# A change to a kernel

A Trainium2 kernel in Tile. Each change is traced through the code before it is run; then its result is given, and at the end why.

## The inputs

From the reference program:

~~~python
kernel_name = 'mk_adj_resnorm_d2_adj_64_78966a'
def setup_inputs(seed: int = 0):
    np.random.seed(seed)
    _w = jnp.asarray
    def _rec_inputs():
        import jax
        import jax.numpy as jnp
        _gk = jax.random.key(seed)
        x = -0.0005207 + 1.001 * jax.random.normal(jax.random.fold_in(_gk, 1), (16, 1024, 64), jnp.float32)
        _a = jax.random.bernoulli(jax.random.fold_in(_gk, 2), 0.00390625, (16, 1024, 1024))
        _a = jnp.logical_or(_a, jnp.swapaxes(_a, -1, -2))
        _a = jnp.logical_or(_a, jnp.eye(1024, dtype=bool))
        adj = _a.astype(jnp.int32)
        return x, adj
    x, adj = _rec_inputs()
    def _L0_gnn_setup():
        import jax, jax.numpy as jnp
        import numpy as np
        B, M, D, H, NBT = (256, 128, 64, 8, 5)
        NEG_SLOPE = 0.2
        key = jax.random.key(seed)
        ks = jax.random.split(key, 10)
        s = 1.0 / np.sqrt(D)
        sp = 1.0 / np.sqrt(D * H)
        return {'atom_embeddings': jax.random.normal(ks[0], (B, M, D), dtype=jnp.float32), 'edges': jax.random.randint(ks[1], (B, M, M), 0, NBT, dtype=jnp.int32), 'Wq': jax.random.normal(ks[2], (D, D * H), dtype=jnp.float32) * s, 'bq': jnp.zeros((D * H,), dtype=jnp.float32), 'Wk': jax.random.normal(ks[3], (D, D * H), dtype=jnp.float32) * s, 'bk': jnp.zeros((D * H,), dtype=jnp.float32), 'Wv': jax.random.normal(ks[4], (D, D * H), dtype=jnp.float32) * s, 'bv': jnp.zeros((D * H,), dtype=jnp.float32), 'edge_bias': jax.random.normal(ks[5], (NBT, H), dtype=jnp.float32) * 0.1, 'Wp': jax.random.normal(ks[6], (D * H, D), dtype=jnp.float32) * sp, 'bp': jnp.zeros((D,), dtype=jnp.float32)}
    _L0_gnn_all = _L0_gnn_setup()
    _L0_gnn_in = {k: v for k, v in _L0_gnn_all.items() if k in ('Wq', 'bq', 'Wk', 'bk', 'Wv', 'bv', 'edge_bias', 'Wp', 'bp', )}
    del _L0_gnn_all
    def _L1_gnn_setup():
        import jax, jax.numpy as jnp
        import numpy as np
        ALPHA = 0.2
        NEG_INF = -9000000000000000.0
        key = jax.random.key(seed)
        ks = jax.random.split(key, 6)
        B, N, F_IN, F_OUT = (4, 1024, 64, 64)
        h = jax.random.normal(ks[0], (B, N, F_IN), dtype=jnp.float32)
        adj = jax.random.randint(ks[1], (B, N, N), 0, 2, dtype=jnp.int32)
        lin_w = jax.random.normal(ks[2], (F_OUT, F_IN), dtype=jnp.float32) * (1.0 / np.sqrt(F_IN))
        lin_b = jax.random.normal(ks[3], (F_OUT,), dtype=jnp.float32) * 0.02
        W_w = jax.random.normal(ks[4], (F_OUT, 2 * F_OUT), dtype=jnp.float32) * (1.0 / np.sqrt(2 * F_OUT))
        a = jax.random.normal(ks[5], (F_OUT, 1), dtype=jnp.float32) * (1.414 / np.sqrt(F_OUT))
        return {'h': h, 'adj': adj, 'lin_w': lin_w, 'lin_b': lin_b, 'W_w': W_w, 'a': a}
    _L1_gnn_all = _L1_gnn_setup()
    _L1_gnn_in = {k: v for k, v in _L1_gnn_all.items() if k in ('lin_w', 'lin_b', 'W_w', 'a', )}
    del _L1_gnn_all
    return {
        "x": x,
        "adj": adj,
        "L0_gnn_Wq": _L0_gnn_in["Wq"],
        "L0_gnn_bq": _L0_gnn_in["bq"],
        "L0_gnn_Wk": _L0_gnn_in["Wk"],
        "L0_gnn_bk": _L0_gnn_in["bk"],
        "L0_gnn_Wv": _L0_gnn_in["Wv"],
        "L0_gnn_bv": _L0_gnn_in["bv"],
        "L0_gnn_edge_bias": _L0_gnn_in["edge_bias"],
        "L0_gnn_Wp": _L0_gnn_in["Wp"],
        "L0_gnn_bp": _L0_gnn_in["bp"],
        "L1_gnn_lin_w": _L1_gnn_in["lin_w"],
        "L1_gnn_lin_b": _L1_gnn_in["lin_b"],
        "L1_gnn_W_w": _L1_gnn_in["W_w"],
        "L1_gnn_a": _L1_gnn_in["a"],
    }
~~~

## The kernel

This version passes the check below. Parts that the changes do not touch are left out, as marked.

~~~python
from contextlib import ExitStack
import concourse.bass as bass
import concourse.tile as tile
from concourse import mybir
from concourse.bass import ds, ts
from concourse.masks import make_identity
from concourse._compat import with_exitstack
F32 = mybir.dt.float32
I32 = mybir.dt.int32
AF = mybir.ActivationFunctionType
ALU = mybir.AluOpType
NEG = -(2.0**100)
SLOPE = 0.2
EPS = 1e-5
GR = 8
SEG = 256
WIN = 34
CAP2 = 60
# ... lines 19 to 27 left out
):
    nc = tc.nc
    B, N, D = x.shape
    H = edge_bias.shape[1]
    HD = H * D
    P = 128
    NT = N // P
# ... lines 35 to 38 left out
    cst = ctx.enter_context(tc.tile_pool(name="cst", bufs=1))
    dram = ctx.enter_context(tc.tile_pool(name="dram", bufs=2, space=bass.MemoryType.DRAM))
    fast = ExitStack()
    fst = fast.enter_context(tc.tile_pool(name="fst", bufs=1))
# ... lines 43 to 45 left out
    ident = cst.tile([P, P], F32, name="ident")
    make_identity(nc, ident)
    eps = cst.tile([P, 1], F32, name="eps")
# ... lines 49 to 51 left out
    def sub(n):
        return slice(n * D, n * D + D)
# ... lines 54 to 59 left out
    def halves(name, cols_):
        t = fst.tile([P] + cols_, F32, tag=name, name=name)
        nc.gpsimd.memset(t, 0.0)
        return t
# ... lines 64 to 66 left out
    def head_T(w, name):
        t = tmp.tile([P, NC, D], F32, tag=name, name=name)
        for c in range(NC):
            pw = bank(f"{name}_{c}")
            nc.tensor.transpose(pw[:, 0, 0:D], w[:, ts(c, P)], ident[0:D, 0:D])
            nc.vector.tensor_copy(t[:, c, :], pw[:, 0, 0:D])
        return t
    wqT, wkT, wvT = (head_T(w, n) for w, n in ((wq_l, "wqT"), (wk_l, "wkT"), (wv_l, "wvT")))
    def columns(b, name):
        t = tmp.tile([P, NC], F32, tag=name, name=name)
        nc.sync.dma_start(t, b.rearrange("(c p) -> p c", p=P))
        return t
    bq_c, bk_c, bv_c = (columns(b, n) for b, n in ((bq, "bq_c"), (bk, "bk_c"), (bv, "bv_c")))
    QS1 = 1.0 / float(D) ** 0.5
# ... lines 81 to 87 stand in the diff
        pw = bank(f"h_{h}")
        pc = bank(f"hc_{h}")
        for n in range(2):
            o = sub(n)
            nc.tensor.matmul(pw[o, 0, 0:D], wqT[r, c, :], wkT[r, c, :], start=True, stop=True)
            nc.tensor.matmul(pw[o, 1, 0:D], wvT[r, c, :], wp_l[r, c, :], start=True, stop=True)
            nc.tensor.matmul(pw[o, 2, 0:1], wkT[r, c, :], bq_c[r, c : c + 1], start=True, stop=True)
# ... lines 95 to 103 stand in the diff
    eb1 = tmp.tile([1, H], F32, name="eb1")
    nc.sync.dma_start(eb1, edge_bias[1:2, :])
    nc.vector.tensor_tensor(wc1, wc1, eb1, ALU.add)
    wc_row = tmp.tile([1, 2, H, GR], F32, name="wc_row")
    for n in range(2):
        nc.vector.tensor_copy(wc_row[:, n, :, :], wc1.unsqueeze(2).to_broadcast([1, H, GR]))
    wcb = fst.tile([P, 1], F32, name="wcb")
    pw = bank("wcb")
    nc.tensor.matmul(
        pw[:, 0, 0:1], wc_row.rearrange("o n h i -> o (n h i)"), ones[0:1, 0:1], start=True, stop=True
# ... lines 114 to 118 left out
    pw = bank("bpv")
# ... lines 120 to 132 left out
    pw = bank("ww")
# ... lines 134 to 137 left out
    lin2 = halves("lin2", [2, D])
    w1h = halves("w1h", [2, D])
    w2d = fst.tile([P, D], F32, name="w2d")
    pw = bank("lin")
# ... lines 142 to 146 left out
        for k, dst in enumerate((lin2[o, n, :], w1h[o, n, :], w2d[o, :])):
# ... lines 148 to 150 left out
    pw = bank("ub")
# ... lines 152 to 155 left out
    rows_b = fst.tile([P, 2, D], F32, name="rows_b")
    pw = bank("rows_b")
    nc.tensor.matmul(pw[:, 0, 0 : 2 * D], ones[0:1, :], ub_r.rearrange("o k d -> o (k d)"), start=True, stop=True)
    nc.vector.tensor_copy(rows_b.rearrange("p k d -> p (k d)"), pw[:, 0, 0 : 2 * D])
    NQ = D // GR
# ... lines 161 to 205 left out
    nc.gpsimd.iota(revc, [[-1, SEG]], base=SEG, channel_multiplier=0, allow_small_or_imprecise_dtypes=True)
    jrow = fst.tile([P, SEG // P], F32, name="jrow")
    nc.gpsimd.iota(jrow, [[-P, SEG // P]], base=SEG, channel_multiplier=-1, allow_small_or_imprecise_dtypes=True)
    bad = cst.tile([P, 1], F32, name="bad")
    nc.vector.memset(bad, 0.0)
    setup.close()
    CORNERS = ((0, 0), (1, 1), (0, 1), (1, 0))
    NG = N // GR
    NSEG = N // SEG
    SLOTS = P
    SHARE = 2 * WIN - CAP2
# ... lines 217 to 222 stand in the diff
    dbl = fast.enter_context(tc.tile_pool(name="g_dbl", bufs=2))
    sml = fast.enter_context(tc.tile_pool(name="g_sml", bufs=4))
    ps_g = fast.enter_context(tc.tile_pool(name="ps_g", bufs=2, space=bass.MemoryType.PSUM))
    ps_s = fast.enter_context(tc.tile_pool(name="ps_s0", bufs=1, space=bass.MemoryType.PSUM))
    ps_p = fast.enter_context(tc.tile_pool(name="ps_p", bufs=2, space=bass.MemoryType.PSUM))
    ps_z = fast.enter_context(tc.tile_pool(name="ps_z", bufs=1, space=bass.MemoryType.PSUM))
    def by_rows(ap, n):
        return ap[n * 512 : n * 512 + 512, :].rearrange("(t r) d -> r t d", r=D)
    def columns_T(ps, src):
        for t in range(NT):
            for n in range(2):
                nc.tensor.matmul(ps[sub(n), ts(t, D)], src[:, t, :], ident[:, sub(n)], start=True, stop=True)
    def rows_T(ps, src, w):
        for t in range(src.shape[1] // D):
            for n in range(2):
                nc.tensor.matmul(ps[sub(n), t, :], src[:, ts(t, D)], w(n), start=True, stop=True)
    def prepare(b, res):
        xs = dbl.tile([P, NT, D], F32, tag="xs", bufs=3, name=f"xs_{b}")
        dg = sml.tile([P, NT], I32, tag="dg", bufs=2, name=f"dg_{b}")
# ... lines 242 to 250 left out
        kb = per.tile([P, NSEG, SEG + 8 * (MULT - 1)], F32, tag="kb", name=f"kb_{b}")
        lst = per.tile([P, NSEG, KEPT], F32, tag="lst", name=f"lst_{b}")
        for hs in range(2):
            ab = per.tile([P, NT, 2, SEG], BF16, tag="ab", name=f"ab_{b}_{hs}")
            for T in range(NT):
                ad = dbl.tile([P, 2, SEG], I32, tag="ad", bufs=3, name=f"ad_{b}_{hs}_{T}")
                nc.sync.dma_start(
                    ad, adj[b, ts(T, P), :].rearrange("p (n c) -> p n c", n=2)[:, :, hs * SEG : hs * SEG + SEG]
                )
                nc.vector.tensor_scalar(ab[:, T, :, :], ad, 1.0 - TINY, 0.0, ALU.subtract, ALU.max)
                if T % 4 // 2 == hs:
# ... lines 262 to 274 stand in the diff
            )
# ... lines 276 to 282 stand in the diff
        nc.vector.tensor_scalar(flags[:, 4:8], lst[:, :, 0], 2.0**20, None, ALU.is_ge)
        k8, c8 = ints(8, "k8"), ints(8, "c8")
        nc.vector.tensor_copy(k8, lst[:, :, 0:8])
        nc.vector.tensor_scalar(c8, k8, KEY - 1, None, ALU.bitwise_and)
        left = ints(8, "left0")
        nc.vector.tensor_scalar(left, k8, SHIFT, None, ALU.logical_shift_right)
        for j in range(MULT):
            less = ints(8, f"left{j + 1}")
            nc.vector.tensor_scalar(less, left, -1.0, None, ALU.add)
            nc.vector.tensor_tensor(less, less, left, ALU.bitwise_and)
            nc.vector.tensor_scalar(less, less, -float(LAST), 0.0, ALU.add, ALU.max)
            nc.vector.tensor_tensor(left, left, less, ALU.subtract)
            dst = lst[:, :, 0:8] if j == 0 else kb[:, :, SEG + 8 * j - 8 : SEG + 8 * j]
# ... lines 296 to 302 stand in the diff
                nc.vector.max(lst[:, s, ts(r, 8)], src[:, s, :])
# ... lines 304 to 310 stand in the diff
        wv_ = win.rearrange("p (s a) k -> p s a k", a=2)
        nc.vector.tensor_copy(wv_[:, :, 0, :], lv[:, :, 0, 0:WIN])
        nc.vector.tensor_copy(wv_[:, :, 1, 0:SHARE], lv[:, :, 1, FIRST:WIN])
        nc.vector.tensor_copy(wv_[:, :, 1, SHARE:WIN], lv[:, :, 1, 0:FIRST])
        who = ints(WIN, "who")
        nc.vector.tensor_scalar(who, win, SHIFT, None, ALU.logical_shift_right)
        nc.vector.tensor_scalar(win, win, KEY - 1, None, ALU.bitwise_and)
        col = per.tile([P, NSEG, WIN], BF16, tag="col", name=f"col_{b}")
        nc.vector.scalar_tensor_tensor(col, who, 0.5, win, ALU.is_ge, ALU.mult)
        col_d = dram.tile([NT, NSEG, 2, NQ, WIN], BF16, tag="col_d", bufs=4, name=f"col_d_{b}")
        for n in range(2):
            for s in range(NSEG):
                nc.sync.dma_start(col_d[:, s, n], col[sub(n), s, :])
        hv = who.rearrange("p (s a) k -> p s a k", a=2)
        slot = per.tile([P, 2, CAP2], BF16, tag="slot", name=f"slot_{b}")
        nc.vector.tensor_copy(slot[:, :, 0:FIRST], hv[:, :, 0, 0:FIRST])
        nc.vector.tensor_tensor(slot[:, :, FIRST:WIN], hv[:, :, 0, FIRST:WIN], hv[:, :, 1, 0:SHARE], ALU.max)
        nc.vector.tensor_copy(slot[:, :, WIN:CAP2], hv[:, :, 1, SHARE:WIN])
        both = sml.tile([P, 2, SHARE], F32, tag="both", bufs=2, name=f"both_{b}")
        nc.vector.tensor_tensor(both, hv[:, :, 0, FIRST:WIN], hv[:, :, 1, 0:SHARE], ALU.min)
# ... lines 331 to 337 stand in the diff
                r = slice(D * n + GR * q, D * n + GR * q + GR)
                nc.sync.dma_start(
                    rows_s[r],
                    slot_d[sub(n), :].rearrange("(t q) k -> q t k", q=NQ)[q].unsqueeze(0)
                    .to_broadcast([GR, NT, 2 * CAP2]),
                )
        mask = dbl.tile([P, NT, SLOTS], BF16, tag="mask", bufs=4, name=f"mask_{b}")
        nc.vector.tensor_scalar(mask[:, :, 0 : 2 * CAP2], rows_s, code, NEG, ALU.not_equal, ALU.mult)
        dgf = sml.tile([P, NT], F32, tag="dgf", bufs=2, name=f"dgf_{b}")
# ... lines 347 to 358 left out
        res[b] = (xs, col_d, mask)
    def thirds(src, tag, nm):
        t3 = dbl.tile([P, 3, NT, D], BF16, tag=tag, bufs=3, name=f"{tag}_{nm}")
        rest = src
        less = per.tile([P, NT, D], F32, tag="less", name=f"less_{tag}_{nm}")
        for k in range(3):
            nc.gpsimd.tensor_copy(t3[:, k, :, :], rest)
            if k < 2:
# ... lines 367 to 457 stand in the diff
                for n in range(2):
                    nc.tensor.matmul(pq[sub(n), h, :], aqk[:, n, h, :], self.xT[:, ts(t, D)], start=True, stop=True)
            nc.vector.tensor_tensor(
                qp.rearrange("p q h i -> p h q i"), pq.rearrange("p h (q i) -> p h q i", i=GR),
# ... lines 462 to 468 stand in the diff
                for p in range(4):
                    for n, c_ in CORNERS:
                        q = 2 * p + c_
                        w, src = (
                            (rep_q[sub(n), q, :, :], self.mask[sub(n), t, :]) if k else (qp[sub(n), q, :, :], xg[sub(n), q, :])
                        )
                        nc.tensor.matmul(
# ... lines 476 to 507 stand in the diff
                    nc.tensor.transpose(pt[:, p, :], ls[:, p, :], ident)
                w = dbl.tile([P, 4, P], F32, tag="w", bufs=3, name=f"w_{nm}")
                nc.scalar.copy(w, pt)
                self.w[t].append(w)
        def attend(self, t):
            xn, w_ = self.xn.pop(t), self.w.pop(t)
            zz = ps_z.tile([P, NQ, D], F32, tag="z", name=f"z_{self.b}_{t}")
            for q in range(NQ):
                for n in range(2):
                    nc.tensor.matmul(
                        zz[sub(n), q, :], xn[:, q, sub(n)], w_[n][:, q // 2, sub(q % 2)], start=True, stop=True
                    )
            if t % 2 == 0:
                self.zT = dbl.tile([P, H, 2, NQ, GR], F32, tag="zT", bufs=1, name=f"zT_{self.b}_{t}")
            nc.scalar.copy(
# ... lines 523 to 528 stand in the diff
                    nc.tensor.matmul(
                        po[sub(c_), n, 0, :], wvp[sub(n), 2 * h + c_, :],
                        self.zT[sub(n), 2 * h + c_, :, :, :].rearrange("p o q i -> p (o q i)"),
                        start=(h == 0), stop=(h == H // 2 - 1),
                    )
# ... lines 534 to 563 stand in the diff
                for n in range(2):
# ... lines 565 to 571 stand in the diff
                ub, self.u[:, t, :].unsqueeze(1).to_broadcast([P, NQ, D]), in_q.unsqueeze(2).to_broadcast([P, NQ, D]),
                ALU.mult,
            )
# ... lines 575 to 581 stand in the diff
            for n, c_ in CORNERS:
                nc.tensor.matmul(
                    pz[sub(c_), n, :, :], w2d[sub(n), :],
                    xg[sub(n), :, :].rearrange("p (g c) k -> p c g k", c=2)[:, c_, :, :], start=True, stop=False,
                )
            for p in range(4):
                for n, c_ in CORNERS:
                    nc.tensor.matmul(
                        pz[sub(c_), n, p, :], ub[sub(n), 2 * p + c_, :], rw[sub(n), :], start=False, stop=(p == 3)
                    )
            self.r[t] = []
            for n in range(2):
                r = dbl.tile([P, 4, SLOTS], F32, tag="r", bufs=3, name=f"r_{self.b}_{t}_{n}")
# ... lines 595 to 605 stand in the diff
                    o = slice(32 * f, 32 * f + 32)
                    if k < 2:
# ... lines 608 to 626 stand in the diff
            xn, eT = self.xn.pop(t), self.e.pop(t)
            pa = ps_g.tile([P, D], F32, tag="g", name=f"pa_{nm}")
            for q in range(NQ):
                for n in range(2):
                    nc.tensor.matmul(
                        pa[sub(n), ts(q, GR)], xn[:, q, sub(n)], eT[:, D * n + GR * q : D * n + GR * q + GR],
                        start=True, stop=True,
                    )
# ... lines 635 to 647 stand in the diff
            y = per.tile([P, NT, D], F32, tag="y1", name=f"y1_{b}")
            ex = per.tile([P, NT, D], F32, tag="ex", name=f"ex_{b}")
# ... lines 650 to 705 stand in the diff
    nc.tensor.matmul(pbad[0:1, 0:1], bad, ones[:, 0:1], start=True, stop=True)
    nc.vector.tensor_copy(any_bad, pbad[0:1, 0:1])
    fast.close()
    def all_pairs(dcst, one, two, wide, rows, small, ps_s, ps_t, ps_o):
        w_aug = []
        for n, (w, b) in enumerate(((wq, bq), (wk, bk), (wv, bv))):
            t = dcst.tile([D + 1, HD], F32, name=f"w_aug{n}")
            nc.sync.dma_start(t[0:D, :], w)
            nc.sync.dma_start(t[D : D + 1, :], b.unsqueeze(0))
            w_aug.append(t)
# ... lines 716 to 727 left out
        pt = ps_t.tile([P, 4, P], F32, tag="t", name="pt_w")
# ... lines 729 to 747 left out
        lo = dcst.tile([P, H], F32, name="lo")
# ... lines 749 to 758 left out
        step = dcst.tile([P, H], F32, name="step")
# ... lines 760 to 772 left out
            t = one.tile([D + 1, N], F32, tag="xT", name=name)
# ... lines 774 to 780 left out
        def moments(mv, y, j, name):
            st = small.tile([P, 6], F32, tag="st", name=f"st_{name}")
            nc.vector.bn_stats(st, y[:, j, :])
            nc.vector.bn_aggr(mv[:, j, :], st)
        def normalise(dst, y, mv, name):
            sd = small.tile([P, NT], F32, tag="sd", name=f"sd_{name}")
            nc.scalar.activation(sd, mv[:, :, 1], AF.Sqrt, bias=eps)
            rs = small.tile([P, NT], F32, tag="rs", name=f"rs_{name}")
# ... lines 789 to 793 left out
        def transpose_into(dst, src, name):
            for c in range(NT // 4):
                pt = ps_t.tile([P, 4, P], F32, tag="t", name=f"pt_{name}_{c}")
# ... lines 797 to 802 left out
        def layer0(b, xs):
            xT = with_ones(xs, "xT0")
# ... lines 805 to 822 left out
            def kinds(T):
                oh = wide.tile([P, 4, N], F32, tag="wide", name=f"oh_{T}")
                for q in range(4):
                    ad = rows.tile([P, N], I32, tag="adj", bufs=3, name=f"ad_{T}_{q}")
                    src = adj[ds(b, 1), T * P + 32 * q : T * P + 32 * q + 32, :].rearrange("o p n -> (o p) n")
# ... lines 828 to 833 left out
            mv = one.tile([P, NT, 2], F32, tag="mv", name="mv0")
            pT, oT = {}, {}
            def scores(T, c):
# ... lines 837 to 852 left out
                ls, ms = [], []
                for r in range(2):
                    up = rows.tile([P, N], F32, tag="up", bufs=2, name=f"up_{T}_{c}_{r}")
                    nc.scalar.activation(
                        up, ss[r], AF.Relu, bias=base[:, 2 * c + r : 2 * c + r + 1],
                        scale=(1.0 - SLOPE) / SLOPE,
                    )
                    lr = rows.tile([P, N], F32, tag="lr", name=f"lr_{T}_{c}_{r}")
                    mx = small.tile([P, 1], F32, tag="mx", name=f"mx_{T}_{c}_{r}")
                    nc.vector.tensor_tensor_reduce(
                        out=lr, in0=ss[r], in1=up, op0=ALU.add, op1=ALU.max, scale=1.0, scalar=-3.0e38,
                        accum_out=mx,
                    )
                    nm = small.tile([P, 1], F32, tag="nm", name=f"nm_{T}_{c}_{r}")
# ... lines 867 to 870 left out
            def weights(T, c, ls, ms):
                for r in range(2):
                    sm = small.tile([P, 1], F32, tag="sm", name=f"sm_{T}_{c}_{r}")
                    nc.scalar.activation(ls[r], ls[r], AF.Exp, bias=ms[r], accum_out=sm)
                    rs = small.tile([P, 1], F32, tag="ri", name=f"ri_{T}_{c}_{r}")
                    nc.vector.reciprocal(rs, sm)
                    nc.vector.tensor_scalar(ls[r], ls[r], rs, None, ALU.mult)
            def attend(T, c, ls):
# ... lines 879 to 909 left out
            for g in range(NT // GI):
                for c in range(NC):
                    for it in range(GI):
                        T = g * GI + it
                        ls, ms = scores(T, c)
# ... lines 915 to 962 left out
                mx = small.tile([P, 1], F32, tag="mx", name=f"mx1_{T}")
# ... lines 964 to 967 left out
                ng = small.tile([P, 1], F32, tag="nm", name=f"nm1_{T}")
# ... lines 969 to 1013 left out
            mv = one.tile([P, NT, 2], F32, tag="mv", name="mv1")
# ... lines 1015 to 1032 left out
    with ExitStack() as st:
        pools = [
            st.enter_context(tc.tile_pool(name=n, bufs=k))
            for n, k in (("dcst", 1), ("one", 1), ("two", 2), ("wide", 3), ("rows", 4), ("small", 6))
        ]
        pools += [
            st.enter_context(tc.tile_pool(name=n, bufs=2, space=bass.MemoryType.PSUM))
# ... lines 1040 to 1056 left out
    arrays, args = {}, []
# ... lines 1058 to 1069 left out
~~~

## The check

Each version is built for the chip and then run in the instruction-level simulator with its race detector on. The run must end, and the outputs must be finite and agree with the reference within bounds. A version can fail by a data race, a semaphore race, a deadlock, NaN or inf, wrong values, a read of memory that it has not written, or a refusal by the build. The simulator fills memory that was never written with NaN and refuses most reads of bytes that still belong to an earlier tile. Tile gives a tile its slot at its first write; tiles of one tag take their slots in the order in which the code first writes them, while other ready work may be reordered; a deadlock over slots is found when the kernel is built. The race detector takes semaphore waits and drains, with what follows from them, as order. Queue order serves between TensorE's matmuls and transposes, except in the row-tile case below; on another engine it does not order a compute instruction's write after an earlier compute instruction's read, whatever the distance. It also counts as data races, when nothing orders them, two engines on one PSUM bank and 32-partition quadrant, reads included; two matmuls from different row tiles of one tiling mode into one bank and quadrant; and two Pool instructions in which different Q7 cores both read or both write the same 16 partitions, the cores being counted from each operand's start partition. A wait on an engine's compute instruction covers its earlier compute instructions. Most reads of SBUF or PSUM bytes last written under another tensor's name are refused, padding included.

## Change 1, to the kernel above

~~~diff
--- before.py
+++ after.py
@@ -81,7 +81,7 @@
     aqk = halves("aqk", [2, H, D])
     wvp = fst.tile([P, H, D], F32, name="wvp")
     qb = fst.tile([P, H], F32, name="qb")
-    wc16 = halves("wc16", [2, GR, 2, H, GR])
+    wc8 = halves("wc8", [GR, H, GR])
     wc1 = tmp.tile([1, H], F32, name="wc1")
     for h in range(H):
         c, r = h // 2, sub(h % 2)
@@ -95,9 +95,8 @@
             nc.tensor.matmul(pw[o, 3, 0:1], wqT[r, c, :], bk_c[r, c : c + 1], start=True, stop=True)
             nc.vector.tensor_scalar(aqk[o, n, h, :], pw[o, 0, 0:D], QS1, None, ALU.mult)
             nc.vector.tensor_copy(wvp[o, h, :], pw[o, 1, 0:D])
-            for c_ in range(2):
-                for i in range(GR):
-                    nc.vector.tensor_scalar(wc16[o, c_, i, c_, h, i : i + 1], pw[o, 3, 0:1], QS1, None, ALU.mult)
+            for i in range(GR):
+                nc.vector.tensor_scalar(wc8[o, i, h, i : i + 1], pw[o, 3, 0:1], QS1, None, ALU.mult)
         nc.vector.tensor_scalar(qb[:, h : h + 1], pw[:, 2, 0:1], QS1, None, ALU.mult)
         nc.tensor.matmul(pc[0:1, 0, 0:1], bq_c[r, c : c + 1], bk_c[r, c : c + 1], start=True, stop=True)
         nc.vector.tensor_scalar(wc1[:, h : h + 1], pc[0:1, 0, 0:1], QS1, None, ALU.mult)
@@ -217,6 +216,7 @@
     FIRST = WIN - SHARE
     KEY = 2 * SEG
     KEPT = 40
+    PIECES = 19
     MULT = 4
     XX = mybir.AxisListType.X
     per = fast.enter_context(tc.tile_pool(name="g_per", bufs=1))
@@ -262,13 +262,14 @@
                     own = ab[:, T, T // 4, ts(T % 2, P)]
                     nc.gpsimd.tensor_tensor(own, own, no_diag, ALU.mult)
                 if T % 2:
-                    yield
+                    yield 0
             pat = ps_g.tile([P, 2, SEG], F32, tag="g", name=f"pat_{b}_{hs}")
             for T in range(NT):
                 nc.tensor.matmul(
                     pat.rearrange("p a c -> p (a c)"), wz[:, P - NGT - NGT * T : 2 * P - NGT - NGT * T],
                     ab[:, T, :, :].rearrange("p n (t r) -> p t n r", r=D), start=(T == 0), stop=(T == NT - 1),
                 )
+            yield 0
             nc.vector.scalar_tensor_tensor(
                 ka[:, 2 * hs : 2 * hs + 2, 0:SEG], pat, float(KEY), revc.unsqueeze(1).to_broadcast([P, 2, SEG]),
                 ALU.mult, ALU.add,
@@ -276,7 +277,7 @@
             for s in range(2 * hs, 2 * hs + 2):
                 nc.vector.max(lst[:, s, 0:8], ka[:, s, 0:SEG])
                 nc.vector.match_replace(kb[:, s, 0:SEG], lst[:, s, 0:8], ka[:, s, 0:SEG], -1.0)
-            yield
+            yield 0
         def ints(n, name):
             return per.tile([P, NSEG, n], I32, tag=name, name=f"{name}_{b}")
         nc.vector.tensor_scalar(flags[:, 0:4], lst[:, :, 7], float(2 * LAST * KEY), None, ALU.is_ge)
@@ -296,7 +297,7 @@
             nc.vector.scalar_tensor_tensor(dst, left, float(KEY), c8, ALU.mult, ALU.add)
             left = less
         nc.vector.tensor_reduce(flags[:, 8:12], left, XX, ALU.max)
-        yield
+        yield 0
         src, dst = kb, ka
         for r in range(1, KEPT // 8):
             for s in range(NSEG):
@@ -304,7 +305,7 @@
                 if r < KEPT // 8 - 1:
                     nc.vector.match_replace(dst[:, s, :], lst[:, s, ts(r, 8)], src[:, s, :], -1.0)
             src, dst = dst, src
-            yield
+            yield 0
         nc.vector.tensor_scalar(flags[:, 12:16], lst[:, :, WIN], float(KEY), None, ALU.is_ge)
         win = ints(WIN, "win")
         lv = lst.rearrange("p (s a) k -> p s a k", a=2)
@@ -331,7 +332,7 @@
         nc.vector.tensor_reduce(flags[:, 16:18], both, XX, ALU.max)
         slot_d = dram.tile([P, 2 * CAP2], BF16, tag="slot_d", name=f"slot_d_{b}")
         nc.sync.dma_start(slot_d, slot.rearrange("p s k -> p (s k)"))
-        yield
+        yield 0
         rows_s = per.tile([P, NT, 2 * CAP2], BF16, tag="rows_s", name=f"rows_s_{b}")
         for n in range(2):
             for q in range(NQ):
@@ -367,91 +368,100 @@
                 nc.gpsimd.tensor_tensor(less, rest, t3[:, k, :, :], ALU.subtract)
                 rest = less
         return t3
-    def gather(b, t, layer, t3, own_T, col_d):
-        nm = f"{b}_{layer}_{t}"
-        cb = dbl.tile([P, NSEG, 2, NQ, WIN], BF16, tag="cb", bufs=3, name=f"cb_{nm}")
-        nc.sync.dma_start(
-            cb.rearrange("p s n q k -> p (s n q k)"),
-            col_d[t].rearrange("s n q k -> (s n q k)").unsqueeze(0).to_broadcast([P, NSEG * 2 * NQ * WIN]),
-        )
-        f = []
-        for j in range(2):
-            fj = dbl.tile([P, NSEG, 2, NQ, WIN], BF16, tag="f", bufs=4, name=f"f_{nm}_{j}")
-            nc.vector.tensor_scalar(
-                fj.rearrange("p s n q k -> p (s n q k)"), cb.rearrange("p s n q k -> p (s n q k)"),
-                jrow[:, j : j + 1], None, ALU.is_equal,
+    class Tiles:
+        def indicate(self, t):
+            nm = f"{self.b}_{self.layer}_{t}"
+            cb = dbl.tile([P, NSEG, 2, NQ, WIN], BF16, tag="cb", bufs=3, name=f"cb_{nm}")
+            nc.sync.dma_start(
+                cb.rearrange("p s n q k -> p (s n q k)"),
+                self.col_d[t].rearrange("s n q k -> (s n q k)").unsqueeze(0).to_broadcast([P, NSEG * 2 * NQ * WIN]),
             )
-            f.append(fj)
-        xg = dbl.tile([P, NQ, SLOTS], F32, tag=f"xg{layer}", bufs=2, name=f"xg_{nm}")
-        nc.gpsimd.tensor_copy(
-            xg[:, :, 2 * CAP2 : SLOTS], own_T[:, ts(t, D)].rearrange("p (q i) -> p q i", i=GR)
-        )
-        for hs in range(2):
-            pg = ps_g.tile([P, NQ, CAP2], F32, tag="g", name=f"pg_{nm}_{hs}")
+            self.f[t] = []
+            for j in range(2):
+                fj = dbl.tile([P, NSEG, 2, NQ, WIN], BF16, tag="f", bufs=4, name=f"f_{nm}_{j}")
+                nc.vector.tensor_scalar(
+                    fj.rearrange("p s n q k -> p (s n q k)"), cb.rearrange("p s n q k -> p (s n q k)"),
+                    jrow[:, j : j + 1], None, ALU.is_equal,
+                )
+                self.f[t].append(fj)
+            self.xg[t] = dbl.tile([P, NQ, SLOTS], F32, tag=f"xg{self.layer}", bufs=2, name=f"xg_{nm}")
+            nc.gpsimd.tensor_copy(
+                self.xg[t][:, :, 2 * CAP2 : SLOTS], self.xT[:, ts(t, D)].rearrange("p (q i) -> p q i", i=GR)
+            )
+        def gather(self, t, hs):
+            pg = ps_g.tile([P, NQ, CAP2], F32, tag="g", name=f"pg_{self.b}_{self.layer}_{t}_{hs}")
+            f = self.f[t]
             for a_ in range(2):
                 for j in range(2):
                     for k in range(3):
                         cuts = (0, SHARE, WIN) if a_ and j + k == 0 else (0, WIN)
-                        for at, to in zip(cuts, cuts[1:]):
+                        for lo, to in zip(cuts, cuts[1:]):
                             for n in range(2):
                                 nc.tensor.matmul(
-                                    pg[sub(n), :, FIRST * a_ + at : FIRST * a_ + to],
-                                    t3[:, k, 4 * hs + 2 * a_ + j, :], f[j][:, 2 * hs + a_, n, :, at:to],
+                                    pg[sub(n), :, FIRST * a_ + lo : FIRST * a_ + to],
+                                    self.t3[:, k, 4 * hs + 2 * a_ + j, :], f[j][:, 2 * hs + a_, n, :, lo:to],
                                     start=(a_ + j + k == 0), stop=(a_ + j + k == 4),
                                 )
-            dst = xg[:, :, hs * CAP2 : hs * CAP2 + CAP2]
-            if hs and layer:
+            dst = self.xg[t][:, :, hs * CAP2 : hs * CAP2 + CAP2]
+            if hs and self.layer:
                 nc.vector.tensor_copy(dst, pg)
             else:
                 nc.scalar.copy(dst, pg)
-        return xg
-    def by_slots(xg, nm):
-        xn = dbl.tile([P, NQ, P], F32, tag=f"xn{nm[0]}", bufs=2, name=f"xn_{nm}")
-        for m in range(2):
-            pt = ps_p.tile([P, 4, P], F32, tag="p", name=f"pt_{nm}_{m}")
-            for q in range(4):
-                nc.tensor.transpose(pt[:, q, :], xg[:, 4 * m + q, :], ident)
-            nc.scalar.copy(xn[:, ts(m, 4), :], pt)
-        return xn
-    def norm(dst, y, nm):
-        mv = sml.tile([P, NT, 2], F32, tag="mv", bufs=2, name=f"mv_{nm}")
-        for j in range(NT):
-            s6 = sml.tile([P, 6], F32, tag="st", name=f"st_{nm}_{j}")
-            nc.vector.bn_stats(s6, y[:, j, :])
-            nc.vector.bn_aggr(mv[:, j, :], s6)
-        sd = sml.tile([P, NT], F32, tag="sd", name=f"sd_{nm}")
-        nc.scalar.activation(sd, mv[:, :, 1], AF.Sqrt, bias=eps)
-        rs = sml.tile([P, NT], F32, tag="rs", name=f"rs_{nm}")
-        nc.vector.reciprocal(rs, sd)
-        nc.gpsimd.tensor_tensor(dst, y, mv[:, :, 0:1].to_broadcast([P, NT, D]), ALU.subtract)
-        nc.gpsimd.tensor_tensor(dst, dst, rs.unsqueeze(2).to_broadcast([P, NT, D]), ALU.mult)
-    class Layer0:
+            if hs:
+                self.f.pop(t)
+        def turn(self, t):
+            nm = f"{self.b}_{self.layer}_{t}"
+            xg = self.xg.pop(t)
+            self.xn[t] = dbl.tile([P, NQ, P], F32, tag=f"xn{self.layer}", bufs=2, name=f"xn_{nm}")
+            for m in range(2):
+                pt = ps_p.tile([P, 4, P], F32, tag="p", name=f"pt_{nm}_{m}")
+                for q in range(4):
+                    nc.tensor.transpose(pt[:, q, :], xg[:, 4 * m + q, :], ident)
+                nc.scalar.copy(self.xn[t][:, ts(m, 4), :], pt)
+        def begin(self, x_):
+            b = self.b
+            px = ps_g.tile([P, 512], F32, tag="g", name=f"px{self.layer}_{b}")
+            columns_T(px, x_)
+            self.xT = dbl.tile([P, 512], F32, tag=f"xT{self.layer}", name=f"xT{self.layer}_{b}")
+            nc.scalar.copy(self.xT, px)
+            self.t3 = thirds(x_, "x3", f"{self.layer}_{b}")
+            self.f, self.xg, self.xn = {}, {}, {}
+    class Norm:
+        def __init__(self, nm):
+            self.nm = nm
+            self.mv = sml.tile([P, NT, 2], F32, tag="mv", name=f"mv_{nm}")
+        def look(self, y, t):
+            s6 = sml.tile([P, 6], F32, tag="st", name=f"st_{self.nm}_{t}")
+            nc.vector.bn_stats(s6, y[:, t, :])
+            nc.vector.bn_aggr(self.mv[:, t, :], s6)
+        def scale(self, dst, y):
+            rs = sml.tile([P, NT], F32, tag="rs", name=f"rs_{self.nm}")
+            nc.vector.tensor_scalar(rs, self.mv[:, :, 1], EPS, -0.5, ALU.add, ALU.pow)
+            nc.gpsimd.tensor_tensor(dst, y, self.mv[:, :, 0:1].to_broadcast([P, NT, D]), ALU.subtract)
+            nc.gpsimd.tensor_tensor(dst, dst, rs.unsqueeze(2).to_broadcast([P, NT, D]), ALU.mult)
+    class Layer0(Tiles):
+        layer = 0
         def __init__(self, b):
             self.b, (self.xs, self.col_d, self.mask) = b, edges[b]
-            self.t3 = thirds(self.xs, "x3", f"0_{b}")
-            self.xT = dbl.tile([P, 512], F32, tag="xT0", name=f"xT_{b}")
-            px = ps_g.tile([P, 512], F32, tag="g", name=f"px_{b}")
-            columns_T(px, self.xs)
-            nc.scalar.copy(self.xT, px)
+            self.begin(self.xs)
             self.mx = dbl.tile([P, 2, NG // 4], F32, tag="mx", name=f"mx_{b}")
             self.y = dbl.tile([P, NT, D], F32, tag="y", name=f"y0_{b}")
-            self.xg, self.qp, self.xn, self.ls, self.w, self.zT = {}, {}, {}, {}, {}, {}
+            self.norm = Norm(f"0_{b}")
+            self.qp, self.ls, self.den, self.w = {}, {}, {}, {}
         def constants(self):
             b = self.b
             self.rowc = dbl.tile([P, 2, NG // 4], F32, tag="rowc", name=f"rowc_{b}")
-            prc = [ps_g.tile([P, NG // 4], F32, tag="g", name=f"prc_{b}_{n}") for n in range(2)]
-            for j in range(2 * GR):
-                for n in range(2):
+            prc = ps_s.tile([P, 2, 4, SLOTS], F32, tag="s", name=f"prc_{b}")
+            for i in range(GR):
+                for n, c_ in CORNERS:
                     nc.tensor.matmul(
-                        prc[n], wc16[sub(n), j // GR, j % GR, :, :, :].rearrange("p c h i -> p (c h i)"),
-                        self.xT[sub(n), :].rearrange("p (g j) -> p j g", j=2 * GR)[:, j, :],
-                        start=(j == 0), stop=(j == 2 * GR - 1),
+                        prc[sub(c_), n, 0, 0 : NG // 4], wc8[sub(n), i, :, :].rearrange("p h i -> p (h i)"),
+                        self.xT[sub(n), :].rearrange("p (g j) -> p j g", j=2 * GR)[:, GR * c_ + i, :],
+                        start=(i == 0), stop=(i == GR - 1),
                     )
-            for n in range(2):
-                nc.vector.tensor_scalar(self.rowc[:, n, :], prc[n], wcb, None, ALU.add)
-        def fetch(self, t):
+            nc.vector.tensor_scalar(self.rowc, prc[:, :, 0, 0 : NG // 4], wcb, None, ALU.add)
+        def queries(self, t):
             nm = f"{self.b}_{t}"
-            self.xg[t] = gather(self.b, t, 0, self.t3, self.xT, self.col_d)
             qp = dbl.tile([P, NQ, H, GR], F32, tag="qp", name=f"qp_{nm}")
             pq = ps_g.tile([P, H, D], F32, tag="g", name=f"pq_{nm}")
             for h in range(H):
@@ -462,7 +472,7 @@
                 qb.unsqueeze(2).unsqueeze(3).to_broadcast([P, H, NQ, GR]), ALU.add,
             )
             self.qp[t] = qp
-        def weigh(self, t):
+        def score(self, t):
             xg, qp = self.xg[t], self.qp.pop(t)
             both = ps_s.tile([P, 2, 4, SLOTS], F32, tag="s", name=f"s_{self.b}_{t}")
             for k in range(2):
@@ -476,32 +486,38 @@
                             both[sub(c_), n, p, :], w.rearrange("p h i -> p (h i)"), src,
                             start=(k + p == 0), stop=(k + p == 4),
                         )
-            self.ls[t] = []
+            ts_ = slice(4 * t, 4 * t + 4)
+            scs, self.ls[t] = [], []
+            for n in range(2):
+                sc = dbl.tile([P, 4, SLOTS], F32, tag="sc", name=f"sc_{self.b}_{t}_{n}")
+                nc.vector.tensor_tensor(
+                    sc, both[:, n, :, :], self.rowc[:, n, ts_].unsqueeze(2).to_broadcast([P, 4, SLOTS]), ALU.add
+                )
+                scs.append(sc)
             for n in range(2):
                 nm = f"{self.b}_{t}_{n}"
-                at = 4 * t
-                sc = dbl.tile([P, 4, SLOTS], F32, tag="sc", name=f"sc_{nm}")
-                nc.vector.tensor_tensor(
-                    sc, both[:, n, :, :], self.rowc[:, n, at : at + 4].unsqueeze(2).to_broadcast([P, 4, SLOTS]), ALU.add
+                ls = dbl.tile([P, 4, SLOTS], F32, tag="ls", bufs=4, name=f"ls_{nm}")
+                nc.vector.scalar_tensor_tensor(ls, scs[n], SLOPE, scs[n], ALU.mult, ALU.max)
+                nc.vector.tensor_reduce(self.mx[:, n, ts_], ls, XX, ALU.max)
+                neg = sml.tile([P, 4], F32, tag="neg", name=f"neg_{nm}")
+                nc.vector.tensor_scalar(neg, self.mx[:, n, ts_], -1.0, None, ALU.mult)
+                self.ls[t].append((ls, neg))
+        def exps(self, t, n):
+            ls, neg = self.ls[t][n]
+            den = sml.tile([P, 4], F32, tag="den", name=f"den_{self.b}_{t}_{n}")
+            for q in range(4):
+                nc.scalar.activation(
+                    ls[:, q, :], ls[:, q, :], AF.Exp, bias=neg[:, q : q + 1], accum_out=den[:, q : q + 1]
                 )
-                ls = dbl.tile([P, 4, SLOTS], F32, tag="ls", bufs=4, name=f"ls_{nm}")
-                nc.vector.scalar_tensor_tensor(ls, sc, SLOPE, sc, ALU.mult, ALU.max)
-                nc.vector.tensor_reduce(self.mx[:, n, at : at + 4], ls, XX, ALU.max)
-                neg = sml.tile([P, 4], F32, tag="neg", name=f"neg_{nm}")
-                nc.vector.tensor_scalar(neg, self.mx[:, n, at : at + 4], -1.0, None, ALU.mult)
-                den = sml.tile([P, 4], F32, tag="den", name=f"den_{nm}")
-                for q in range(4):
-                    nc.scalar.activation(
-                        ls[:, q, :], ls[:, q, :], AF.Exp, bias=neg[:, q : q + 1], accum_out=den[:, q : q + 1]
-                    )
-                nc.vector.reciprocal(den, den)
-                nc.gpsimd.tensor_tensor(ls, ls, den.unsqueeze(2).to_broadcast([P, 4, SLOTS]), ALU.mult)
-                self.ls[t].append(ls)
-        def turn(self, t):
-            self.xn[t] = by_slots(self.xg.pop(t), f"0_{self.b}_{t}")
+            self.den[t, n] = den
+        def divide(self, t, n):
+            den = self.den.pop((t, n))
+            ls, _ = self.ls[t][n]
+            nc.vector.reciprocal(den, den)
+            nc.gpsimd.tensor_tensor(ls, ls, den.unsqueeze(2).to_broadcast([P, 4, SLOTS]), ALU.mult)
         def turn_weights(self, t):
             self.w[t] = []
-            for n, ls in enumerate(self.ls.pop(t)):
+            for n, (ls, _) in enumerate(self.ls.pop(t)):
                 nm = f"{self.b}_{t}_{n}"
                 pt = ps_p.tile([P, 4, P], F32, tag="p", name=f"pp_{nm}")
                 for p in range(4):
@@ -523,6 +539,8 @@
                 self.zT[:, :, t % 2, :, :].rearrange("p h q i -> p q h i"), zz.rearrange("p q (h i) -> p q h i", i=GR)
             )
         def heads(self, t):
+            if t % 2 == 0:
+                return
             po = ps_s.tile([P, 2, 4, SLOTS], F32, tag="s", name=f"po_{self.b}_{t}")
             for h in range(H // 2):
                 for n, c_ in CORNERS:
@@ -534,30 +552,35 @@
             self.aT = dbl.tile([P, 2, P], F32, tag="aT", name=f"aT_{self.b}_{t}")
             nc.scalar.activation(self.aT, po[:, :, 0, :], AF.Identity, bias=bpv)
         def rows(self, t):
+            if t % 2 == 0:
+                return
             pr = ps_g.tile([P, 2, D], F32, tag="g", name=f"pr_{self.b}_{t}")
             for o in range(2):
                 for n in range(2):
                     nc.tensor.matmul(pr[sub(n), o, :], self.aT[:, n, ts(o, D)], two_i, start=True, stop=True)
-            nc.vector.tensor_tensor(self.y[:, t - 1 : t + 1, :], pr, self.xs[:, t - 1 : t + 1, :], ALU.add)
+            self.pr = pr
+        def residual(self, t):
+            if t % 2 == 0:
+                return
+            nc.vector.tensor_tensor(self.y[:, t - 1 : t + 1, :], self.pr, self.xs[:, t - 1 : t + 1, :], ALU.add)
+            for t_ in (t - 1, t):
+                self.norm.look(self.y, t_)
         def end(self):
+            x1 = dbl.tile([P, NT, D], F32, tag="x1", name=f"x1_{self.b}")
+            self.norm.scale(x1, self.y)
             low = sml.tile([P, 1], F32, tag="low", bufs=2, name=f"low_{self.b}")
             nc.vector.tensor_reduce(low, self.mx.rearrange("p n g -> p (n g)"), XX, ALU.min)
             nc.vector.tensor_scalar(low, low, NEG / 100.0, None, ALU.is_lt)
             nc.vector.tensor_tensor(bad, bad, low, ALU.max)
-            x1 = dbl.tile([P, NT, D], F32, tag="x1", name=f"x1_{self.b}")
-            norm(x1, self.y, f"0_{self.b}")
             return x1
-    class Layer1:
+    class Layer1(Tiles):
+        layer = 1
         def __init__(self, b, x1):
             self.b, self.x1, (_, self.col_d, self.mask) = b, x1, edges[b]
-            px = ps_g.tile([P, 512], F32, tag="g", name=f"px1_{b}")
-            columns_T(px, x1)
-            self.xT = dbl.tile([P, 512], F32, tag="xT1", name=f"xT1_{b}")
-            nc.scalar.copy(self.xT, px)
-            self.t3 = thirds(x1, "x3", f"1_{b}")
+            self.begin(x1)
             self.rden = dbl.tile([P, NT], F32, tag="rden", name=f"rden_{b}")
             self.o = dbl.tile([P, NT, D], F32, tag="o", name=f"o_{b}")
-            self.xg, self.xn, self.e, self.r, self.rows_, self.aT = {}, {}, {}, {}, {}, {}
+            self.e, self.r, self.rows_, self.aT = {}, {}, {}, {}
         def sums(self):
             pu = ps_g.tile([P, NT, D], F32, tag="g", name=f"pu_{self.b}")
             for t in range(NT):
@@ -565,7 +588,7 @@
                     nc.tensor.matmul(pu[sub(n), t, :], self.xT[:, ts(t, D)], w1h[:, n, :], start=True, stop=True)
             self.u = dbl.tile([P, NT, D], F32, tag="u", name=f"u_{self.b}")
             nc.vector.tensor_tensor(self.u, pu, rows_b[:, 0:1, :].to_broadcast([P, NT, D]), ALU.add)
-        def fetch(self, t):
+        def own_rows(self, t):
             nm = f"{self.b}_{t}"
             ub = dbl.tile([P, NQ, D], F32, tag="ub", name=f"ub_{nm}")
             nc.gpsimd.tensor_tensor(
@@ -575,7 +598,6 @@
             rw = dbl.tile([P, SLOTS], F32, tag="rw", name=f"rw_{nm}")
             nc.vector.tensor_scalar(rw, self.mask[:, t, :], 0.0, None, ALU.is_equal)
             self.rows_[t] = ub, rw
-            self.xg[t] = gather(self.b, t, 1, self.t3, self.xT, self.col_d)
         def project(self, t):
             xg, (ub, rw) = self.xg[t], self.rows_.pop(t)
             pz = ps_s.tile([P, 2, 4, SLOTS], F32, tag="s", name=f"pz_{self.b}_{t}")
@@ -595,11 +617,9 @@
                 nc.scalar.activation(r, pz[:, n, :, :], AF.Relu)
                 nc.vector.scalar_tensor_tensor(r, pz[:, n, :, :], SLOPE / (1.0 - SLOPE), r, ALU.mult, ALU.add)
                 self.r[t].append(r)
-        def turn(self, t):
-            self.xn[t] = by_slots(self.xg.pop(t), f"1_{self.b}_{t}")
         def weigh(self, t):
             nm = f"{self.b}_{t}"
-            pe = ps_z.tile([P, SLOTS], F32, tag="e", name=f"e_{nm}")
+            pe = ps_z.tile([P, P], F32, tag="e", name=f"e_{nm}")
             r = self.r.pop(t)
             for k in range(3):
                 for f in (2, 3, 0, 1):
@@ -608,19 +628,22 @@
                         w, src = a_two[:, k, :, :, :].rearrange("p k c i -> p (k c i)"), r[f // 2][:, 2 * (f % 2) + k, :]
                     else:
                         w, src = ident_b[:, o], self.mask[:, t, :]
-                    nc.tensor.matmul(pe[o, :], w, src, start=(k == 0), stop=(k == 2))
+                    nc.tensor.matmul(pe[o, 0:SLOTS], w, src, start=(k == 0), stop=(k == 2))
             m1 = sml.tile([P, 1], F32, tag="m1", name=f"m1_{nm}")
-            nc.vector.tensor_reduce(m1, pe, XX, ALU.max)
+            nc.vector.tensor_reduce(m1, pe[:, 0:SLOTS], XX, ALU.max)
             nc.vector.tensor_scalar(m1, m1, -1.0, None, ALU.mult)
-            e = dbl.tile([P, SLOTS], F32, tag="e", name=f"e_{nm}")
-            nc.scalar.activation(e, pe, AF.Exp, bias=m1, accum_out=self.rden[:, t : t + 1])
+            self.e[t] = pe, m1
+        def exps(self, t):
+            pe, m1 = self.e[t]
+            e = dbl.tile([P, SLOTS], F32, tag="e", name=f"e_{self.b}_{t}")
+            nc.scalar.activation(e, pe[:, 0:SLOTS], AF.Exp, bias=m1, accum_out=self.rden[:, t : t + 1])
             self.e[t] = e
         def turn_weights(self, t):
             nm = f"{self.b}_{t}"
-            pt = ps_p.tile([P, 4, P], F32, tag="p", name=f"pt1_{nm}")
-            nc.tensor.transpose(pt[:, 0, :], self.e[t], ident)
+            pt = ps_z.tile([P, P], F32, tag="e", name=f"pt1_{nm}")
+            nc.tensor.transpose(pt, self.e[t], ident)
             eT = dbl.tile([P, P], F32, tag="eT", name=f"eT_{nm}")
-            nc.vector.tensor_copy(eT, pt[:, 0, :])
+            nc.vector.tensor_copy(eT, pt)
             self.e[t] = eT
         def attend(self, t):
             nm = f"{self.b}_{t}"
@@ -635,13 +658,13 @@
             self.aT[t] = dbl.tile([P, D], F32, tag="aT1", name=f"aT1_{nm}")
             nc.scalar.copy(self.aT[t], pa)
         def rows(self, t):
-            nm = f"{self.b}_{t}"
-            pr = ps_g.tile([P, 1, D], F32, tag="g", name=f"pr1_{nm}")
-            rows_T(pr, self.aT.pop(t), lambda n: lin2[:, n, :])
-            rs = sml.tile([P, 1], F32, tag="rs1", name=f"rs1_{nm}")
+            self.pr = ps_g.tile([P, 1, D], F32, tag="g", name=f"pr1_{self.b}_{t}")
+            rows_T(self.pr, self.aT.pop(t), lambda n: lin2[:, n, :])
+        def residual(self, t):
+            rs = sml.tile([P, 1], F32, tag="rs1", name=f"rs1_{self.b}_{t}")
             nc.vector.reciprocal(rs, self.rden[:, t : t + 1])
             nc.vector.scalar_tensor_tensor(
-                self.o[:, t, :], pr[:, 0, :], rs, rows_b[:, 1, :], ALU.mult, ALU.add
+                self.o[:, t, :], self.pr[:, 0, :], rs, rows_b[:, 1, :], ALU.mult, ALU.add
             )
         def end(self):
             b, o = self.b, self.o
@@ -650,56 +673,86 @@
             nc.vector.tensor_scalar(ex, o, 0.0, None, ALU.min)
             nc.scalar.activation(ex, ex, AF.Exp)
             nc.vector.tensor_scalar(o, o, 0.0, None, ALU.max)
+            yield
             nc.vector.scalar_tensor_tensor(y, ex, -1.0, o, ALU.add, ALU.add)
             nc.gpsimd.tensor_tensor(y, y, self.x1, ALU.add)
-            norm(o, y, f"1_{b}")
+            yield
+            norm = Norm(f"1_{b}")
+            for t in range(NT):
+                norm.look(y, t)
+            norm.scale(o, y)
             for n in range(2):
                 nc.sync.dma_start(by_rows(out[b], n), o[sub(n), :, :])
     LAG = NT + 4
+    AHEAD = 2
     edges, l0, l1 = {}, {}, {}
-    pieces = {}
-    def at(layers, step, name):
+    def at(layers, step, name, *args):
         b, t = divmod(step, NT)
         if b in layers:
-            getattr(layers[b], name)(t)
-    for _ in prepare(0, edges):
-        pass
-    l0[0] = Layer0(0)
-    l0[0].constants()
-    for g in range(NT * B + LAG + 3):
-        at(l1, g - LAG - 3, "rows")
-        if (g - 3) % 2:
+            getattr(layers[b], name)(t, *args)
+    def all_lists():
+        for b in range(1, B):
+            for part in prepare(b, edges):
+                yield part
+            yield None
+    order = [mybir.EngineType.PE, mybir.EngineType.Activation, mybir.EngineType.DVE, mybir.EngineType.Pool]
+    lists, ends = all_lists(), []
+    with tc.manual_schedule(engines=set(order)):
+        for _ in prepare(0, edges):
+            pass
+        for _ in range(PIECES * AHEAD // NT):
+            next(lists, None)
+        l0[0] = Layer0(0)
+        l0[0].constants()
+        l0[0].indicate(0)
+        for g in range(NT * B + LAG + 5):
+            u = g - LAG
+            b, t = divmod(g, NT)
+            at(l0, g - 1, "score")
+            at(l1, u - 3, "rows")
             at(l0, g - 3, "rows")
-        at(l0, g - 1, "weigh")
-        at(l0, g, "fetch")
-        at(l1, g - LAG - 1, "project")
-        at(l0, g - 1, "turn")
-        at(l1, g - LAG - 1, "turn")
-        at(l0, g - 2, "turn_weights")
-        at(l1, g - LAG - 2, "turn_weights")
-        at(l1, g - LAG - 1, "weigh")
-        at(l1, g - LAG, "fetch")
-        at(l0, g - 2, "attend")
-        at(l1, g - LAG - 2, "attend")
-        if (g - 2) % 2:
+            if t == 3 and b - 1 in l1:
+                l1[b - 1].sums()
+            at(l1, u - 3, "residual")
+            at(l0, g - 3, "residual")
+            if t == 2 and b - 1 in l0:
+                x1 = l0[b - 1].end()
+            at(l0, g - 2, "exps", 0)
+            at(l0, g - 2, "divide", 0)
+            at(l0, g, "gather", 0)
+            at(l0, g, "gather", 1)
+            at(l0, g - 2, "exps", 1)
+            at(l0, g, "queries")
+            at(l0, g + 1, "indicate")
+            at(l0, g - 2, "divide", 1)
+            at(l1, u - 1, "project")
+            at(l1, u, "gather", 0)
+            at(l0, g - 1, "turn")
+            at(l1, u - 1, "weigh")
+            at(l1, u - 1, "exps")
+            at(l1, u, "gather", 1)
+            at(l0, g - 2, "turn_weights")
+            at(l1, u - 2, "turn_weights")
+            at(l1, u - 1, "turn")
+            at(l1, u + 1, "indicate")
+            at(l1, u + 1, "own_rows")
+            at(l0, g - 2, "attend")
+            at(l1, u - 2, "attend")
             at(l0, g - 2, "heads")
-        b, t = divmod(g, NT)
-        if t == 2 and 0 < b <= B:
-            l1[b - 1] = Layer1(b - 1, l0.pop(b - 1).end())
-        if t == 3 and 0 < b <= B:
-            l1[b - 1].sums()
-        if t == 6 and b > 1:
-            l1.pop(b - 2).end()
-        if b + 1 < B:
-            if t == 0:
-                pieces[b + 1] = prepare(b + 1, edges)
-            for _ in range(3 if t < 3 else 2):
-                next(pieces[b + 1], None)
-            if t == 6:
-                for _ in pieces[b + 1]:
-                    pass
+            for e in list(ends):
+                if next(e, 0) == 0:
+                    ends.remove(e)
+            if t == 6 and b - 2 in l1:
+                ends.append(l1[b - 2].end())
+                next(ends[-1])
+            for _ in range(PIECES * (t + 1) // NT - PIECES * t // NT):
+                next(lists, None)
+            if t == 2 and b - 1 in l0:
+                l1[b - 1] = Layer1(b - 1, x1)
+                del l0[b - 1]
+            if t == NT - AHEAD and b + 1 < B:
                 l0[b + 1] = Layer0(b + 1)
-            if t == 7:
+            if t == NT - 1 and b + 1 < B:
                 l0[b + 1].constants()
     any_bad = cst.tile([1, 1], I32, name="any_bad")
     pbad = ps_g.tile([P, 512], F32, tag="g", name="pbad")
~~~

### Trace

1. The hunks, in order.
 - `wc16` becomes `wc8`, `halves("wc8", [GR, H, GR])`, written once per `i` instead of per `c_, i`.
 - `PIECES = 19` is new.
 - `prepare` yields 0, with a new yield between the `pat` matmuls (tag "g", `ps_g`, bufs=2) and their DVE reader.
 - `gather` splits into `indicate` (tags cb, f, xg) and `gather(t, hs)` (tag "g"); `by_slots` becomes `turn`; `begin` is shared.
 - `norm` becomes class `Norm`, using `ALU.pow` instead of Sqrt.
 - `constants` moves from tag "g" to tag "s", by corners.
 - `weigh` of Layer0 splits into `score`, `exps`, `divide`; `rows` splits off `residual`.
 - Layer1: `pe` is read in `exps`, and `pt1` moves from tag "p" to tag "e" of `ps_z`; `end` is a generator.
 - The main loop is reordered, with `AHEAD = 2`, `lists`, `ends`, and `tc.manual_schedule` over PE, Activation, DVE and Pool.

2. `wc8` and `constants`. Each half n of `wc8` holds value (i, h, i) with zeros elsewhere from the memset. The output `prc[sub(c_), n, 0, 0 : NG // 4]` is 64 partitions by 32 columns. The tile has 2*4*128*4 = 4096 bytes, so n picks a bank. Do two row tiles meet in one bank? Row tile n writes only bank n, and the `c_` halves lie in different quadrants. By the Trainium skill (PSUM page) `first_mm` clears only the bank times the quadrants written, so the groups of corners (0,0) and (0,1) do not clear each other. The DVE add reads only the 32 written columns. Closed.

3. PSUM total: "g" 2 banks, "s" 2, "p" 2, "z" 1, "e" 1, which is 8. Nothing grows, and `ps_g` cannot hold more than two live "g" tiles.

4. `Norm.scale`: (var + EPS)^-0.5 in fp32, with `rs` [P, NT]. Each `mv[:, t, :]` is written by `look` before `scale`: Layer0 looks at t-1 and t for each odd t, the last at t = 7, at the start of step 8b+2 of the next batch, before `end()`. Closed.

5. The piece count. `prepare` yields 4 times over T, once after `pat`, once after its reader (6 per `hs`, so 12), then 1, 4 and 1, which is 18; `yield None` makes 19. That agrees with `PIECES`. The calls of `next` made by the end of step 8b+t are 4 + 19b + floor(19(t+1)/8): 6, 8, 11, 13, 15, 18, 20, 23 above 19b for t = 0..7. Does `Layer0(b + 1)` at t = 6 find `edges[b + 1]`? 20 is at least 19, and the calls precede the constructor. Closed.

6. The lifetime of `end`: for b-2 = 15 it starts at g = 142, then resumes at 143 and 144. `range(145)` ends at 144, so the third part runs and the output DMAs are issued. Closed.

7. Tags whose bufs are tight, in code order.
 - f, bufs=4: l0 `gather(g, 1)` precedes l0 `indicate(g+1)`, and the l1 gathers precede l1's; never more than 4.
 - neg, 4: two from `score(g-1)` and two awaiting `exps(g-2)`. ls, 4: the same, up to `turn_weights(g-2)`.
 - "e" in `ps_z`, 1: `exps(u-1)` reads `pe` before `turn_weights(u-2)` writes `pt1`.
 - x3, 3: at step 8b+6 the live ones are l0[b], l1[b-1] and l0[b+1].
 - ub and rw, 2: `project(u-1)` precedes `own_rows(u+1)`.

8. xg0, bufs=2: `indicate(g+1)` writes a third tile while `turn(g-1)` still has to read xg(g-1). Does that close a cycle? The Pool copy waits for PE's transposes. The PE work before them (gather, queries, project, l1 gather) needs nothing from a later Pool instruction; the only Pool work in between is `divide(g-2, 1)`, which feeds `turn_weights`, after `turn`. Pool stalls, then proceeds. Closed.

9. Tag "g" across a step. By step 5, call 11 of a batch runs the `hs = 1` matmuls into `pat` and stops at the new `yield 0`; call 12 runs the DVE reader. The count after t = 2 is exactly 11, so `pat` is written in step 8b+2 and its reader is issued near the end of step 8b+3. The other `pat`, between calls 5 and 6, falls inside step t = 0 (after t = 7 the count is 4, then 6), so it does not cross a boundary.

10. Step 8b+3 with b = 2, g = 19. The lists are working on batch 3, so `pat_3_1` is live. Then, in code order:
 - `at(l1, u - 3, "rows")`: u-3 = 4, so l1[0] with t = 4; PE writes `self.pr`, a "g" tile. Two slots are used. The `px1` tile of `Layer1(1, x1)` at g = 18 was released by its ACT copy.
 - `at(l0, g - 3, "rows")`: t = 0, returns.
 - `l1[b - 1].sums()`: l1[1] exists since g = 18; PE's first write of `pu` needs a third "g" slot.
 - DVE inside `sums`: `nc.vector.tensor_tensor(self.u, pu, ...)`.
 - `at(l1, u - 3, "residual")`: DVE reads `self.pr`, the only thing that lets that tile go.
 - Much later, `next(lists, None)`: DVE reads `pat`.

11. Can either slot come free? `pat` is released by a DVE instruction behind the `pu` add. `pr1` is released by the residual's `scalar_tensor_tensor` on DVE, also behind the `pu` add. The `pu` add waits for the PE matmuls into `pu`, which wait for a slot. Could DVE take the residual first? `tc.manual_schedule(engines=set(order))` names DVE and PE, which can only mean that these engines keep code order. Under that reading the circle is closed: PE waits for DVE and DVE waits for PE. The body of `manual_schedule` is not printed; only if it let DVE reorder would this dissolve.

12. Why not earlier? At g = 3 l1 is empty. At g = 11 u-3 = -4, so no `pr1` exists and `pu` takes the second slot. At even t two tiles, `pr1` and `pr`, come from rows, but no `pat` crosses into those steps, and the l1 residual would free one anyway. g = 19 is the first meeting, and it returns at every following t = 3 while lists remain.

13. Other places: `pg`, `pq` and `pa` have their readers directly behind them; tag "s" tiles are consumed before the next first write in every case; `self.pr` is read in the step that sets it. `order` is used only as a set. Nothing else is found.

14. Weighing: values, bank ownership and piece counts hold. The one fault is the "g" slot cycle at g = 19, made by the new yield behind `pat`, by `sums` standing between `rows` and `residual`, and by the fixed engine order. It does not depend on timing and is met while the kernel is built. The forecast is a deadlock over PSUM slots.

Verdict before the run: it deadlocks (chance of passing: 10 in 100).

### Result

The version deadlocked.

~~~text
DeadlockException: Deadlock detected!
Tile dg_5_11090 (needed by I-11092, InstDMACopy from kernel.py::245) is waiting for a slot of tag 'dg' of pool 'g_sml' (bufs=2); all of that tag's slots are held by dg_3_4615, dg_4_7836.
Tile xs_5_11089 (needed by I-11091, InstDMACopy from kernel.py::244) is waiting for a slot of tag 'xs' of pool 'g_dbl' (bufs=3); all of that tag's slots are held by xs_2_2283, xs_3_4614, xs_4_7835.
Tile cb_1_1_1_6974 (needed by I-6975, InstDMACopy from kernel.py::375) is waiting for a slot of tag 'cb' of pool 'g_dbl' (bufs=3); all of that tag's slots are held by cb_1_1_0_6561, cb_2_0_4_6406, cb_2_0_5_6819.
Tile ad_4_0_3_8252 (needed by I-8253, InstDMACopy from kernel.py::257) is waiting for a slot of tag 'ad' of pool 'g_dbl' (bufs=3); all of that tag's slots are held by ad_4_0_0_7847, ad_4_0_1_7851, ad_4_0_2_8249.
Tile pu_1_6297 (needed by I-6298, InstMatmult from kernel.py::588) is waiting for a slot of tag 'g' of pool 'ps_g' (bufs=2); all of that tag's slots are held by pat_3_1_6210, pr1_0_4_6294.
If the tiles on a line above must be live at the same time, raise bufs= for their tag or give some of them another tag.
  line 1118, in kernel: with _tile.TileContext(nc) as tc:
~~~

## Trying a fix

Steps 10 and 11 of the trace found this fault. The last tile line, `pu_1` waiting for a slot of tag 'g' (bufs=2) held by `pat_3_1` and `pr1_0_4`, is step 10's meeting at g = 19. The repair here issues `pr1`'s reader, the l1 `residual`, before `sums` needs a slot.

~~~diff
--- before.py
+++ after.py
@@ -712,8 +712,8 @@
             at(l1, u - 3, "rows")
             at(l0, g - 3, "rows")
+            at(l1, u - 3, "residual")
+            at(l0, g - 3, "residual")
             if t == 3 and b - 1 in l1:
                 l1[b - 1].sums()
-            at(l1, u - 3, "residual")
-            at(l0, g - 3, "residual")
             if t == 2 and b - 1 in l0:
                 x1 = l0[b - 1].end()
~~~

At t = 3, `residual` now frees `pr1` before `pu` is written, so `pat` and `pu` fill the two slots, and later "g" tiles rotate through the second. `sums` still precedes `own_rows(u + 1)`. No space is added. The other tags counted in code order fit, except xg0, whose Pool wait ends with `turn`. What remains is a fault hidden behind this build error, in values or in a left-out line. Chance of passing: 85 in 100.

The patched version was refused by the build.

~~~text
DOES NOT COMPILE: (TensorScalarPtr: I-3095)Source Kernel "kernel:"File "kernel.py",line 439 [INTERNAL_ERROR] [NCC_IXCG864] ISA check failed
 6# 0x00005598A4B4E59B in bin/walrus_driver
[cut]
~~~

### A second try, on top of the first

The first try's deadlock is gone: this message names no slot, and another fault that the deadlock hid now shows. The message, which is cut, reports a failed ISA check (NCC_IXCG864) on a TensorScalarPtr at line 439. Counting from the hunk that starts at line 368, and matching line 375, the `dma_start` of `indicate`, line 439 is the `tensor_scalar` in `Norm.scale`. The change wrote it with `EPS, -0.5, ALU.add, ALU.pow`. The other `tensor_scalar` calls printed do without `ALU.pow`, so that operation is the likely part refused; the message does not name it. The repair must supply 1/sqrt(var + EPS) in accepted instructions. The version before the change had them: a Sqrt ACTIVATE with `bias=eps`, then `nc.vector.reciprocal`. Only this line goes back, with `rs` serving for both.

~~~diff
--- before.py
+++ after.py
@@ -437,5 +437,6 @@
         def scale(self, dst, y):
             rs = sml.tile([P, NT], F32, tag="rs", name=f"rs_{self.nm}")
-            nc.vector.tensor_scalar(rs, self.mv[:, :, 1], EPS, -0.5, ALU.add, ALU.pow)
+            nc.scalar.activation(rs, self.mv[:, :, 1], AF.Sqrt, bias=eps)
+            nc.vector.reciprocal(rs, rs)
             nc.gpsimd.tensor_tensor(dst, y, self.mv[:, :, 0:1].to_broadcast([P, NT, D]), ALU.subtract)
             nc.gpsimd.tensor_tensor(dst, dst, rs.unsqueeze(2).to_broadcast([P, NT, D]), ALU.mult)
~~~

Both instructions stood in the passing version, so the build should accept them, and the in-place reciprocal matches that of `den`. No tile is added. Activation now stands inside `scale`, but its only inputs, `mv` and `eps`, are written earlier in code order, and `reciprocal` follows directly, so no wait circle forms. The risk left is in the simulator: a race or values in the reordered loop, which neither build failure could show. Chance of passing: 85 in 100.

The patched version passed the check.

The run confirms both repairs together in the simulator: the reordered `residual` and `sums`, and the Sqrt with `reciprocal`. The patched version was not run on a chip. No run tested the `residual` move for values alone, and neither refusal text names `ALU.pow`. The patch cures both faults. It gives up the change's computing of `rs` on DVE alone: Activation computes the square root again. The printed lines show no other place to mend.

## Why change 1 failed

The rule is slot arithmetic under a fixed engine order: when all slots of a tag are held, a tile's first write must not need a slot that only reads waiting for that write, through data or engine order, can free. Here both reads stand on DVE behind the `pu` add. A first write that merely stands in the code before the read can be harmless, as with xg0 in step 8, where the read does not wait for it. It comes from the order in which the code writes tiles of one tag, and from `tc.manual_schedule`, which keeps DVE and PE in code order.

In the kernel before the change, `pat` was read with no yield in between, and `pr` was read inside `rows`, so neither tile stayed held while `sums` asked for a slot.

The second fault follows another rule: arithmetic that is right on paper still has to be an instruction that the build's ISA check accepts. The fused add and `ALU.pow` in `Norm.scale` was refused. With a Sqrt ACTIVATE and a reciprocal in its place the build went through, which bears out that this instruction was at fault; which field of it the check rejects is not shown.

On a chip. The build stops while the instructions are being ordered, so no program exists and nothing reaches a chip.

The trace in hindsight. Steps 9 to 11 decided the deadlock: the `pat` that crosses at count 11, the three "g" tiles at g = 19, and DVE order. Step 11 rested on a guess about the unprinted body of `manual_schedule`; the deadlock supports its reading that DVE keeps code order.

Step 14 is false where it says "The one fault": the build later refused the `ALU.pow` instruction. Step 4 closed that line on its arithmetic and on when `mv` is written, and did not ask whether the build would accept the instruction. The patched version passed, which is in keeping with steps 2 and 6, both still in force there, and with the count of step 5. The pow form of step 4 was never run.

To carry over. When a generator's new yield separates a PSUM tile's writer from its reader and engines keep code order, count that tag's live tiles at each step it crosses, and where a first write finds every slot held, ask whether each read able to release one waits for that write, through data or engine order. A deadlock found in the build can hide a later refusal, so check separately each instruction form that is new to the kernel.
